# A change to a kernel

A Trainium2 kernel in raw Bass. Each change is traced through the code before it is run; then its result is given, and at the end why.

## The inputs

From the reference program:

~~~python
kernel_name = 'mk_adj_preln_d2_adj_r2_c76716'
_drawn_inputs = setup_inputs
def setup_inputs(seed: int=0):
    np.random.seed(seed)
    _w = jnp.asarray
    def _rec_inputs():
        import jax
        import jax.numpy as jnp
        _gk = jax.random.key(seed)
        x = -0.000929 + 1 * jax.random.normal(jax.random.fold_in(_gk, 1), (4096, 128), jnp.float32)
        _a = jax.random.bernoulli(jax.random.fold_in(_gk, 2), 0.00195312, (4096, 4096))
        _a = jnp.logical_or(_a, jnp.swapaxes(_a, -1, -2))
        _a = jnp.logical_or(_a, jnp.eye(4096, dtype=bool))
        adj = _a.astype(jnp.int32)
        return (x, adj)
    x, adj = _rec_inputs()
    def _L0_gnn_setup():
        import jax, jax.numpy as jnp
        import numpy as np
        from jax import lax
        N = 4096
        D = 128
        CHUNK = 128
        key = jax.random.key(seed)
        k1, k2 = jax.random.split(key)
        x = jax.random.normal(k1, (N, D), dtype=jnp.float32)
        adj = jax.random.randint(k2, (N, N), 0, 2, dtype=jnp.int32)
        return {'x': x, 'adj': adj}
    _L0_gnn_all = _L0_gnn_setup()
    _L0_gnn_in = {k: v for k, v in _L0_gnn_all.items() if k in ()}
    del _L0_gnn_all
    def _L1_gnn_setup():
        import jax, jax.numpy as jnp
        import numpy as np
        N = 4096
        D_IN = 128
        D_OUT = 128
        ALPHA = 0.2
        NEG = -9000000000000000.0
        key = jax.random.key(seed)
        k1, k2, k3, k4 = jax.random.split(key, 4)
        input = jax.random.normal(k1, (N, D_IN), dtype=jnp.float32)
        adj = jax.random.randint(k2, (N, N), 0, 2, dtype=jnp.int32)
        lim_w = 1.414 * np.sqrt(6.0 / (D_IN + D_OUT))
        W = jax.random.uniform(k3, (D_IN, D_OUT), jnp.float32, -lim_w, lim_w)
        lim_a = 1.414 * np.sqrt(6.0 / (2 * D_OUT + 1))
        a = jax.random.uniform(k4, (2 * D_OUT, 1), jnp.float32, -lim_a, lim_a)
        return {'input': input, 'adj': adj, 'W': W, 'a': a}
    _L1_gnn_all = _L1_gnn_setup()
    _L1_gnn_in = {k: v for k, v in _L1_gnn_all.items() if k in ('W', 'a')}
    del _L1_gnn_all
    return {'x': x, 'adj': adj, 'L1_gnn_W': _L1_gnn_in['W'], 'L1_gnn_a': _L1_gnn_in['a']}
def setup_inputs(seed=0):
    import zlib
    import numpy as np
    out = dict(_drawn_inputs(seed))
    spreads = {}
    factors = {}
    for name, (base, spread) in spreads.items():
        noise = np.random.default_rng([zlib.crc32(name.encode()), seed]).standard_normal(out[name].shape)
        drawn = base * np.exp(spread * noise) if base else spread * noise
        out[name] = jnp.asarray(drawn.astype(out[name].dtype))
    for name, factor in factors.items():
        out[name] = (out[name] * factor).astype(out[name].dtype)
    return out
~~~

## The kernel

This version passes the check below. Parts that the changes do not touch are left out, as marked.

~~~python
import math
import concourse.bass as bass
from concourse import mybir
from contextlib import ExitStack
F32, F16, I32 = mybir.dt.float32, mybir.dt.float16, mybir.dt.int32
ALU, ACT, AX = mybir.AluOpType, mybir.ActivationFunctionType, mybir.AxisListType
P = 128
N = 4096
D = 128
C = N // P
TI = 512
TILES = N // TI
ROWS = TI // P
PAIR = 2
STEPS = C // PAIR
UNIT = 4
UNITS = STEPS // UNIT
UCOLS = UNIT * PAIR * P
W = PAIR * TI
MARK = 1024.0
HSCALE = 4096.0
ONE_BITS = 15360.0
QUAD = 4
SUBSETS = 1 << QUAD
GROUPS = C // QUAD
WORDS = GROUPS * P
SLOTS = 8
FETCHES = 6
NG = 4
MID = 64.5
EPS = 1e-5
FAR = 2.0 ** 93
ALPHA = 0.2
TINY = 1e-18
STEEP_LOG = 32.0
STEEP = math.exp(STEEP_LOG)
def gnn_two_layers(nc, x, adj, w, a, out):
    ctx = ExitStack()
    with ctx:
        def sb(name, shape, dt, at=None):
            return (at or ctx).enter_context(nc.sbuf_tensor(name, shape, dt))
        ident_h = sb("ident_h", [P, P], F16)
        ident32 = sb("ident32", [P, P], F32)
        order_w = sb("order_w", [P, P], F16)
        x_rows = x.rearrange("(c p) d -> p c d", p=P)
        out_rows = out.rearrange("(c p) d -> p c d", p=P)
        edge_units = nc.dram_tensor("edge_units", (TILES * UNITS * P, UNIT * W), F16).ap()
        subset_max = nc.dram_tensor("subset_max", (SUBSETS * WORDS, D), F32).ap()
        w_in, x1_in = ctx.enter_context(nc.semaphore("w_in")), ctx.enter_context(nc.semaphore("x1_in"))
        w_sb = sb("w_sb", [P, D + 1], F32)
        a12 = sb("a12", [P, 2], F32)
        x1 = sb("x1", [P, C, D], F32)
        with ExitStack() as maxima:
            best = sb("best", [P, N], F32, maxima)
            left = sb("left", [P, C, D], F32, maxima)
            entry = sb("entry", [P, C, FETCHES], I32, maxima)
            found = sb("found", [P, NG, FETCHES, D], F32, maxima)
            with ExitStack() as layer0:
                h_hi = sb("h_hi", [P, C, D], F16, layer0)
                h_lo = sb("h_lo", [P, C, D], F16, layer0)
                bit_w = sb("bit_w", [P, QUAD, P], F16, layer0)
                word = sb("word", [P, GROUPS, P], F16, layer0)
                layers(nc, adj, x_rows, w, a, edge_units, subset_max, out_rows, w_sb, a12, w_in, x1, x1_in, h_hi, h_lo, ident_h, ident32, order_w, bit_w, word,
                       best, left, entry, found)
def wait_apart(eng, sem, value, passed):
    eng.wait_ge(sem, value)
    eng.sem_inc(passed, 1)
def layers(nc, adj, x_rows, w, a, edge_units, subset_max, out_rows, w_sb, a12, w_in, hs, x1_in, h_hi, h_lo, ident_h, ident32, order_w, bit_w, word,
           best, left, entry, found):
    ctx = ExitStack()
    with ctx:
        sb = lambda name, shape, dt: ctx.enter_context(nc.sbuf_tensor(name, shape, dt))
        ps = lambda name, shape, dt: ctx.enter_context(nc.psum_tensor(name, shape, dt))
        sem = lambda name: ctx.enter_context(nc.semaphore(name))
        PAIRS = TILES * STEPS
        LAG = 6
        RESTS = 6
        KEEP = 2
        KEPT = 3
        STAGES = 4
        LOADS = PAIRS // KEEP
        AHEAD = 4
        KCOLS = KEEP * PAIR * P
# ... lines 84 to 86 left out
        depth = sb("depth", [P, 4, W], F16)
        first = sb("first", [P, 4, W], F16)
        second = sb("second", [P, 4, W], F16)
        rest = sb("rest", [P, RESTS, W], F16)
        acc = sb("acc", [P, 2, W], F32)
        keys = sb("keys", [P, 2, ROWS, WORDS], F32)
# ... lines 93 to 101 left out
        flip_ps, flip_i, key_ps = late_ps[:, 0:TI].bitcast(F16), late_ps[:, 0:TI].bitcast(I32), late_ps[:, TI:W]
        HALF = C // 2
        EIGHTH = C // 8
        QUARTER = C // 4
# ... lines 106 to 108 left out
        diff_i, diff = lent[:, WORDS:WORDS + P].bitcast(I32), lent[:, WORDS + P:WORDS + 2 * P]
        x_stats = lent[:, WORDS + 2 * P:WORDS + 2 * P + 6 * C].rearrange("p (c s) -> p c s", s=6)
        x_mom = lent[:, WORDS + 4 * P:WORDS + 4 * P + 2 * C].rearrange("p (c s) -> p c s", s=2)
        x_std, x_rstd, x_eps = lent[:, WORDS + 5 * P:WORDS + 5 * P + C], lent[:, WORDS + 6 * P:WORDS + 6 * P + C], lent[:, WORDS + 7 * P:WORDS + 7 * P + 1]
        x_in = [sem(f"x_in{i}") for i in range(4)]
        iotas, x_var, x_root, x_step = sem("iotas"), sem("x_var"), sem("x_root"), sem("x_step")
        hs_ready, hi_ready, lo_ready = sem("hs_ready"), sem("hi_ready"), sem("lo_ready")
        lo_first = sem("lo_first")
        landed = [sem(f"landed{i}") for i in range(STAGES)]
        kept = [sem(f"kept{i}") for i in range(KEPT)]
        consts_made = sem("consts_made")
        flipped, edge_ready, ordered = sem("flipped"), sem("edge_ready"), sem("ordered")
        first_ready, depth_ready, second_ready, rest_ready = sem("first_ready"), sem("depth_ready"), sem("second_ready"), sem("rest_ready")
        picked, raised = sem("picked"), sem("raised")
        digested, keyed, folded = sem("digested"), sem("keyed"), sem("folded")
        topped, entry_ready, halved, reduced = sem("topped"), sem("entry_ready"), sem("halved"), sem("reduced")
        gathered = [[sem(f"gathered{i}_{k}") for k in range(2)] for i in range(NG)]
        chained, cleared = sem("subset_joined"), sem("subset_cleared")
        saved = [sem(f"saved{i}") for i in range(4)]
        saved_one = sem("saved_one")
        over_ready = sem("over_ready")
        again_go, again_in, again_sel, again_pick, again_max = (sem("again_" + e) for e in ("go", "in", "sel", "pick", "max"))
        apart_pe, apart_dve, apart_sp = (sem("apart_" + e) for e in ("pe", "dve", "sp"))
        anew_x, anew_rows, anew_mom, anew_std, anew_scaled, anew_h, anew_col, anew_moved, anew_step = (
            sem("anew_" + e) for e in ("x", "rows", "mom", "std", "scaled", "h", "col", "moved", "step"))
        CHAINS = ((3, 1, 2), (7, 3, 4), (15, 7, 8), (11, 3, 8), (5, 1, 4), (13, 5, 8), (6, 2, 4), (14, 6, 8), (9, 1, 8), (10, 2, 8), (12, 4, 8))
        SINGLES = {1: 0, 2: 1, 4: 2, 8: 3}
        subset_rows = subset_max.rearrange("(m p g) d -> m p g d", p=P, g=GROUPS)
        one_of = lambda b: hs.rearrange("p (g b) d -> p b g d", b=QUAD)[:, b, :, :]
        spare = lambda i: keys[:, 1, i, :].rearrange("p (g d) -> p g d", d=D)
        slot_of = {m: i % 4 for i, (m, _, _) in enumerate(CHAINS)}
        many_of = lambda m: one_of(SINGLES[m]) if m in SINGLES else spare(slot_of[m])
        GR = C // ROWS
        LAST = GR - 1
        PARTS = ((0, 1), (1, 2), (2, 4), (4, 6), (6, LAST), (LAST, GR))
        TRIO = 3
        ORDER = [(q, c) for lo, hi in ((0, 2),) + PARTS[2:] for q in range(TRIO) for c in range(lo * ROWS, hi * ROWS)]
        ORDER += [(q, c) for q in range(TRIO, TILES) for c in range(C)]
        PLACE = {at: n for n, at in enumerate(ORDER)}
        ENDS = [PLACE[q, C - 1] for q in range(TILES)]
        LOADED = list(dict.fromkeys(q * UNITS + c // (UNIT * PAIR) for q, c in ORDER))
        UNIT_AT = {m: k for k, m in enumerate(LOADED)}
        UNIT_END = [max(n for n, (q, c) in enumerate(ORDER) if q * UNITS + c // (UNIT * PAIR) == m) for m in LOADED]
        HALVED = (PAIRS - 1 - STEPS - 2 - LAG) // QUAD + 1
        EDGES = 4
        WEIGHTS = 6
        ALL = TILES * C
        PER = UNIT * PAIR
        x1, h, h_t = hs, left, best
# ... lines 158 to 166 left out
        def carve(cols):
            marks[0] += cols
            return room[:, marks[0] - cols:marks[0]]
# ... lines 170 to 178 left out
        APART = TI // 2
        THIRD = 136
# ... lines 181 to 215 left out
        with nc.Block() as block:
            @block.sync
            def _(sp):
                def load(n):
                    q, u = n // (STEPS // KEEP), n % (STEPS // KEEP)
                    sp.dma_start(stage[:, n % STAGES, :, :],
                                 adj[q * TI:(q + 1) * TI, u * KCOLS:(u + 1) * KCOLS].rearrange("(r p) j -> p r j", p=P)).then_inc(landed[n % STAGES], 16)
                def keep(n):
                    at, m = n % KEPT * KEEP, n * KEEP // UNIT
                    to = n * KEEP % UNIT * W
                    sp.wait_ge(edge_ready, (n + 1) * KEEP)
                    sp.dma_start(edge_units[m * P:(m + 1) * P, to:to + KEEP * W],
                                 edge_t[:, at:at + KEEP, :].rearrange("p s n -> p (s n)")).then_inc(kept[n % KEPT], 16)
                for i in range(4):
                    sp.dma_start(xs[:, i * QUARTER:(i + 1) * QUARTER, :], x_rows[:, i * QUARTER:(i + 1) * QUARTER, :]).then_inc(x_in[i], 16)
                for n in range(STAGES):
                    load(n)
                sp.dma_start(w_sb[:, 0:D], w).then_inc(w_in, 16)
                sp.dma_start(a12[:, 0:1], a[0:D, :]).then_inc(w_in, 16)
                sp.dma_start(a12[:, 1:2], a[D:2 * D, :]).then_inc(w_in, 16)
                for n in range(LOADS):
                    if n + STAGES < LOADS:
# ... lines 238 to 240 left out
                    if n == UNITS * 4:
                        sp.wait_ge(chained, len(CHAINS))
                        sp.wait_ge(saved_one, 64)
                        sp.dma_start(hs[:, :, :], x_rows).then_inc(x1_in, 16)
                for i in range(KEPT):
                    sp.wait_ge(kept[i], 16 * len(range(i, LOADS, KEPT)))
                for m in range(EDGES):
                    sp.wait_ge(flipped, (LOADS - STAGES + m + 1) * KEEP)
                    at = LOADED[m]
                    sp.dma_start(units[:, m, :], edge_units[at * P:(at + 1) * P, :]).then_inc(edge_in[m], 16)
                for m in range(EDGES, TILES * UNITS):
                    at = LOADED[m]
                    sp.wait_ge(made, UNIT_END[m - EDGES] + 1)
                    sp.dma_start(units[:, m % EDGES, :], edge_units[at * P:(at + 1) * P, :]).then_inc(edge_in[m % EDGES], 16)
                q = TILES - 1
                sp.wait_ge(last_done, 1)
                sp.dma_start(out_rows[:, q * ROWS:(q + 1) * ROWS, :], low[:, q % 2, :, :]).then_inc(last_stored, 16)
                sp.wait_ge(last_stored, 16)
                sp.wait_ge(stored[0], 16 * (TILES // 2))
# ... lines 260 to 262 left out
                with sp.If(redo > 0):
                    sp.dma_start(hs[:, :, :], x_rows).then_inc(anew_x, 16)
                    with sp.Fori(0, TILES) as q:
                        with sp.Fori(0, UNITS) as u:
                            with sp.Fori(0, UNIT * PAIR) as k:
                                wait_apart(sp, again_go, (q * UNITS + u) * (UNIT * PAIR) + k + 1, apart_sp)
                                sp.dma_start(edge_t[:, 0, 0:TI], edge_units[bass.ds((q * UNITS + u) * P, P), bass.ds(k * TI, TI)]).then_inc(again_in, 16)
                    with sp.Fori(0, C) as r:
                        wait_apart(sp, redo_go, r + 1, passed_sp)
                        sp.dma_start(rows_i, adj[bass.ds(r * P, P), :]).then_inc(redo_in, 16)
                        wait_apart(sp, redo_done, r + 1, passed_sp)
                        sp.dma_start(out_rows[:, bass.ds(r, 1), :], low[:, 0, 0:1, :]).then_inc(redo_out, 16)
                    sp.wait_ge(redo_out, 16 * C)
                sp.end_ifs()
            @block.gpsimd
            def _(pool):
# ... lines 279 to 281 left out
                for i in range(2, 8):
                    pool.wait_ge(hi_ready, i // 2 + 1)
                    part = slice(i * EIGHTH, (i + 1) * EIGHTH)
                    nc.gpsimd.tensor_tensor(h_lo[:, part, :], hs[:, part, :], h_hi[:, part, :], ALU.subtract).then_inc(lo_ready, 1)
                pool.wait_ge(hs_ready, 4)
                for m, b in SINGLES.items():
# ... lines 288 to 298 left out
                for n in range(C):
                    if n == LAST * ROWS - 2:
                        pool.wait_ge(folded, LAST)
                        pool.wait_ge(w_in, 48)
                        nc.gpsimd.tensor_scalar(a_wide[:, D:2 * D], ones[:, :], a12[:, 0:1], None, ALU.mult).then_inc(wide_made, 1)
                        nc.gpsimd.tensor_scalar(a_wide[:, 0:D], ones[:, :], a12[:, 1:2], None, ALU.mult).then_inc(wide_made, 1)
                    pool.wait_ge(entry_ready, n + 1)
                    if n >= NG:
                        pool.wait_ge(reduced, n - NG + 1)
                    for s in range(FETCHES):
                        if n < LAST * ROWS - 1:
                            pool.wait_ge(raised, 2 * (STEPS + 2 + QUAD * n) + 4 + s)
                        else:
                            b, t = (n, s - 2) if s >= 2 else (n - 1, FETCHES + s - 2)
# ... lines 313 to 315 left out
                def cut(q):
# ... lines 317 to 319 left out
                    al, ll = att[:, q % 2, :, :], low[:, q % 2, :, :]
                    nc.gpsimd.tensor_scalar(ll, al, 0.0, None, ALU.min).then_inc(low_made, 1)
                    nc.gpsimd.tensor_scalar(al, al, 0.0, -1.0, ALU.max, ALU.add).then_inc(kept_made, 1)
                    pool.wait_ge(kept_made, q + 1)
                    nc.gpsimd.tensor_tensor(al, al, x1[:, q * ROWS:(q + 1) * ROWS, :], ALU.add).then_inc(summed_up, 1)
                    pool.wait_ge(summed_up, q + 1)
                    pool.wait_ge(low_exp, q + 1)
                    nc.gpsimd.tensor_tensor(ll, ll, al, ALU.add).then_inc(finished, 1)
                    pool.wait_ge(finished, q + 1)
                    nc.gpsimd.dma_start(out_rows[:, q * ROWS:(q + 1) * ROWS, :], ll).then_inc(stored[q % 2], 16)
                for q in range(TILES - 1):
                    cut(q)
            @block.scalar
            def _(act):
                def edges(g):
                    act.wait_ge(flipped, g + 1)
                    n = g // KEEP
                    if g % KEEP == 0 and n >= KEPT:
                        act.wait_ge(kept[n % KEPT], 16 * (n // KEPT))
                    nc.scalar.activation(edge_t[:, g % (KEPT * KEEP), :].bitcast(I32), flip_i[:, :], ACT.Copy, scale=ONE_BITS).then_inc(edge_ready, 1)
                def select(g):
                    act.wait_ge(ordered, g + 1)
                    if g >= 4:
                        act.wait_ge(picked, 2 * g - 7)
                        act.wait_ge(second_ready, g // 2 - 1)
                        act.wait_ge(rest_ready, g // 2 - 1)
                    nc.scalar.activation(first[:, g % 4, :], order_ps[:, :], ACT.Relu, scale=-1.0, bias=1.0 - MARK).then_inc(first_ready, 1)
                    nc.scalar.activation(depth[:, g % 4, :], order_ps[:, :], ACT.Abs, bias=MARK - MID).then_inc(depth_ready, 1)
                def key(n):
                    q, g = n // GROUPS, n % GROUPS
                    if n == GROUPS:
                        for i in range(4):
                            act.wait_ge(saved[i], 48)
                    if g == 0 and q >= 2:
                        act.wait_ge(topped, ROWS * (q - 1))
                    act.wait_ge(digested, 2 * n + 2)
                    nc.scalar.activation(keys[:, q % 2, :, g * P:(g + 1) * P], key_ps[:, :].rearrange("p (r w) -> p r w", w=P), ACT.Copy).then_inc(keyed, 1)
                def spread(i):
                    half = slice(i * HALF, (i + 1) * HALF)
                    act.wait_ge(x_var, i + 1)
                    nc.scalar.activation(x_std[:, half], x_mom[:, half, 1], ACT.Sqrt, bias=x_eps).then_inc(x_root, 1)
                def high(i):
                    part = slice(i * QUARTER, (i + 1) * QUARTER)
                    act.wait_ge(hs_ready, i + 1)
                    nc.scalar.activation(h_hi[:, part, :], hs[:, part, :], ACT.Copy).then_inc(hi_ready, 1)
                def move(g):
                    act.wait_ge(col_put, g + 1)
                    nc.scalar.activation(group(h_t, g), col_ps(g)[:, :], ACT.Copy).then_inc(col_took, 1)
                def root(i):
                    lo, hi = PARTS[i]
                    act.wait_ge(mom_made, i + 1)
                    nc.scalar.activation(std[:, lo * ROWS:hi * ROWS], mom[:, lo * ROWS:hi * ROWS, 1], ACT.Sqrt, bias=eps[:, :]).then_inc(std_made, 1)
                def normalise(i):
                    lo, hi = PARTS[i]
                    act.wait_ge(scaled, i + 1)
                    for g in range(lo, hi):
                        for c in range(g * ROWS, (g + 1) * ROWS):
                            nc.scalar.activation(h[:, c, :], x1[:, c, :], ACT.Relu, scale=rstd[:, c:c + 1], bias=shift[:, c:c + 1]).then_inc(h_made, 1)
                        if g > lo:
                            move(g - 1)
# ... lines 380 to 388 left out
                select(1)
                edges(3)
                select(2)
                high(2)
                high(3)
                for g in range(PAIRS):
                    if g % 2 == 0 and g >= 4:
                        key(g // 2 - 2)
                    if g + 3 < PAIRS:
                        select(g + 3)
                    if g + AHEAD < PAIRS:
                        edges(g + AHEAD)
                    if g == PAIRS - 4:
                        act.wait_ge(small_put, 1)
                        nc.scalar.activation(w_t[:, :], wt_ps, ACT.Copy).then_inc(small_took, 1)
                    if g == PAIRS - 3:
                        act.wait_ge(small_put, 2)
                        nc.scalar.activation(w_sb[:, D:D + 1], wa_ps[:, 0:1], ACT.Copy).then_inc(small_took, 1)
                        nc.scalar.activation(wa[:, :], wa_ps, ACT.Copy).then_inc(small_took, 1)
                    if g == PAIRS - 2:
                        root(0)
                        normalise(0)
                key(PAIRS // 2 - 2)
                move(0)
                root(1)
                key(PAIRS // 2 - 1)
                def curve(g):
                    act.wait_ge(wh_put, g + 1)
                    nc.scalar.activation(slope[:, g * ROWS:(g + 1) * ROWS], t_of(g), ACT.Exp, scale=1.0 - ALPHA, bias=shifts[:, 0:1])
                    nc.scalar.activation(gain[:, g * ROWS:(g + 1) * ROWS], t_of(g), ACT.Exp, scale=ALPHA, bias=shifts[:, 1:2]).then_inc(curves, 1)
                    nc.scalar.activation(wh[:, g * ROWS:(g + 1) * ROWS, D], t_of(g), ACT.Exp, scale=ALPHA, bias=shifts[:, 1:2]).then_inc(wh_last, 1)
                def bound(q):
                    if q >= 4:
                        act.wait_ge(made, ENDS[q - 4] + 1)
                    act.wait_ge(source_put, q + 1)
                    nc.scalar.activation(limit[:, q % 4, :], source_ps(q)[:, :], ACT.Exp, scale=ALPHA - 1.0, bias=shifts[:, 0:1]).then_inc(limited, 1)
                def gather_wh(g):
                    act.wait_ge(curves, g + 1)
                    for c in range(g * ROWS, (g + 1) * ROWS):
                        nc.scalar.activation(wh[:, c, 0:D], wh_of(g, c % ROWS), ACT.Copy, scale=gain[:, c:c + 1]).then_inc(wh_made, 1)
                def norm(q):
                    act.wait_ge(rden_made, q + 1)
                    if q >= 2:
                        act.wait_ge(finished, q - 1)
                    for b in range(ROWS):
                        r = q * ROWS + b
                        nc.scalar.activation(att[:, q % 2, b, :], out_ps(q, b)[:, 0:D], ACT.Copy, scale=rden[:, r:r + 1]).then_inc(normed, 1)
                    if q == TILES - 1:
                        act.wait_ge(last_low, 1)
                    else:
                        act.wait_ge(low_made, q + 1)
                    nc.scalar.activation(low[:, q % 2, :, :], low[:, q % 2, :, :], ACT.Exp).then_inc(low_exp, 1)
# ... lines 441 to 469 left out
                with act.If(redo > 0):
                    act.wait_ge(anew_mom, 1)
                    nc.scalar.activation(std, mom[:, :, 1], ACT.Sqrt, bias=eps[:, :]).then_inc(anew_std, 1)
                    act.wait_ge(anew_scaled, 1)
                    for c in range(C):
                        nc.scalar.activation(h[:, c, :], x1[:, c, :], ACT.Relu, scale=rstd[:, c:c + 1], bias=shift[:, c:c + 1]).then_inc(anew_h, 1)
                    for g in range(GR):
                        act.wait_ge(anew_col, g + 1)
                        nc.scalar.activation(group(h_t, g), banks[g][:, :], ACT.Copy).then_inc(anew_moved, 1)
                    for g in range(GR):
                        act.wait_ge(redo_put, 10 + g)
                        nc.scalar.activation(wh[:, g * ROWS:(g + 1) * ROWS, 0:D], banks[g][:, :].rearrange("p (c d) -> p c d", d=D), ACT.Copy).then_inc(redo_wh, 1)
                    with act.Fori(0, C) as r:
                        wait_apart(act, redo_shift, r + 1, passed_act)
                        nc.scalar.activation(score, score, ACT.Exp, bias=top[:, 1:2]).then_inc(redo_exp, 1)
                        wait_apart(act, redo_low, r + 1, passed_act)
                        nc.scalar.activation(low[:, 0, 0, :], low[:, 0, 0, :], ACT.Exp).then_inc(redo_lexp, 1)
                act.end_ifs()
            @block.tensor
            def _(pe):
# ... lines 490 to 503 left out
                def rank(g):
                    pe.wait_ge(edge_ready, g + 1)
                    if g >= 1:
                        pe.wait_ge(depth_ready, g)
                    for c in range(PAIR):
                        last = nc.tensor.matmul(order_ps[:, c * TI:(c + 1) * TI], order_w[:, :], edge_t[:, g % (KEPT * KEEP), c * TI:(c + 1) * TI],
                                                start=True, stop=True)
                    last.then_inc(ordered, 1)
                def pick(g, k):
                    p = g % STEPS
                    if k == 0:
                        pe.wait_ge(first_ready, g + 1)
                        if g < STEPS // 4:
                            pe.wait_ge(lo_first, 1)
                        elif g < STEPS:
                            pe.wait_ge(lo_ready, g * PAIR // EIGHTH - 1)
                    else:
                        pe.wait_ge(second_ready, g // 2 + 1)
                    if g >= 1:
                        pe.wait_ge(raised, 2 * (g - 1) + k + 1)
                    s = first[:, g % 4, :] if k == 0 else second[:, g % 4, :]
                    for c in range(PAIR):
                        for part, half_h in enumerate((h_hi, h_lo)):
                            last = nc.tensor.matmul(pick_ps[k][:, c * TI:(c + 1) * TI], half_h[:, p * PAIR + c, :],
                                                    s[:, c * TI:(c + 1) * TI], start=part == 0, stop=part == 1)
                    last.then_inc(picked, 1)
                def digest(n, half):
                    if half == 0:
                        pe.wait_ge(rest_ready, n + 1)
                        if n >= 1:
                            pe.wait_ge(keyed, n)
                        nc.tensor.matmul(key_ps[:, :], ones_h[0:1, :], word[0:1, n % GROUPS:n % GROUPS + 1, :].broadcast_to((1, ROWS, P)), start=True, stop=False)
                    for r in range(half * ROWS // 2, (half + 1) * ROWS // 2):
                        for b in range(QUAD):
                            g, c = 2 * n + b // PAIR, b % PAIR
                            last = nc.tensor.matmul(key_ps[:, r * P:(r + 1) * P], rest[:, g % RESTS, c * TI + r * P:c * TI + (r + 1) * P],
                                                    bit_w[:, b, :], start=False, stop=r == ROWS - 1 and b == QUAD - 1)
                    last.then_inc(digested, 1)
                def rows(g):
                    if g == 0:
                        pe.wait_ge(depth_ready, PAIRS)
                        pe.wait_ge(folded, 2)
                    elif g == 2:
                        pe.wait_ge(folded, 4)
                        pe.wait_ge(raised, 2 * PAIRS - 1)
                    elif g == 4:
                        pe.wait_ge(col_took, 4)
                    elif g == 5:
                        pe.wait_ge(limited, 3)
                    elif g == 6:
                        pe.wait_ge(col_took, 5)
                    elif g == LAST:
                        pe.wait_ge(folded, TILES)
                        pe.wait_ge(joined, LAST)
                    for c in range(ROWS):
                        last = nc.tensor.transpose(row_ps(g)[:, c * P:(c + 1) * P], best[:, (g * ROWS + c) * P:(g * ROWS + c + 1) * P], ident32[:, :])
                    last.then_inc(rows_put, 1)
# ... lines 561 to 575 left out
                def sources(q):
                    if q == 0:
                        pe.wait_ge(raised, 2 * PAIRS)
                    elif q == 1:
                        pe.wait_ge(limited, 1)
# ... lines 581 to 589 left out
                def project(g):
# ... lines 591 to 594 left out
                    elif g == 1:
                        pe.wait_ge(keyed, PAIRS // 2)
                    else:
                        pe.wait_ge(wh_made, g * ROWS)
# ... lines 599 to 630 left out
                for g in range(PAIRS):
# ... lines 632 to 636 left out
                    if g == PAIRS - 4:
                        pe.wait_ge(edge_ready, PAIRS)
                        pe.wait_ge(w_in, 48)
                        nc.tensor.transpose(wt_ps, w_sb[:, 0:D], ident32[:, :]).then_inc(small_put, 1)
                    if g == PAIRS - 3:
                        pe.wait_ge(small_took, 1)
# ... lines 643 to 656 left out
                pe.wait_ge(t_top, 1)
                nc.tensor.transpose(turn_ps, peaks[:, 0:1], ident32[:, :]).then_inc(t_turned, 1)
                pe.wait_ge(t_all, 1)
                nc.tensor.matmul(spread_ps, ones[0:1, :], peaks[0:1, 1:2], start=True, stop=True).then_inc(t_spread, 1)
# ... lines 661 to 735 left out
            def _(dve):
                V = nc.vector
                def chain(i):
                    m, part, bit = CHAINS[i]
                    if i >= 4:
                        dve.wait_ge(saved[i % 4], 16 * (i // 4))
                    if i:
                        dve.wait_ge(chained, i)
                    V.tensor_tensor(spare(i % 4), many_of(part), one_of(SINGLES[bit]), ALU.max).then_inc(chained, 1)
                def seconds(m):
                    at = 2 * m % 4
                    dve.wait_ge(depth_ready, 2 * m + 2)
                    if m >= 2:
                        dve.wait_ge(picked, 4 * (m - 1))
                    V.tensor_scalar(second[:, at:at + 2, :], depth[:, at:at + 2, :], MID - 1, None, ALU.is_equal).then_inc(second_ready, 1)
                def rests(m):
                    at, to = 2 * m % 4, 2 * m % RESTS
                    if 2 * m >= RESTS:
                        dve.wait_ge(digested, 2 * (m - RESTS // 2 + 1))
                    V.tensor_scalar(rest[:, to:to + 2, :], depth[:, at:at + 2, :], MID - 1.5, None, ALU.is_lt).then_inc(rest_ready, 1)
                def take(g, k):
                    q, p = g // STEPS, g % STEPS
                    dve.wait_ge(picked, 2 * g + k + 1)
                    if p == 0 and k == 0:
                        if q >= 2:
                            dve.wait_ge(folded, q - 1)
                        V.tensor_scalar(acc[:, q % 2, :], pick_ps[k][:, :], 0.0, None, ALU.max).then_inc(raised, 1)
                    else:
                        dve.wait_ge(raised, 2 * g + k)
                        V.tensor_tensor(acc[:, q % 2, :], pick_ps[k][:, :], acc[:, q % 2, :], ALU.max).then_inc(raised, 1)
                def fold(q):
                    dve.wait_ge(raised, 2 * (q + 1) * STEPS)
                    V.tensor_tensor(best[:, q * TI:(q + 1) * TI], acc[:, q % 2, 0:TI], acc[:, q % 2, TI:W], ALU.max).then_inc(folded, 1)
                def search(n):
                    dve.wait_ge(keyed, (n // ROWS + 1) * GROUPS)
                    V.max(tops[:, n, :], keys[:, n // ROWS % 2, n % ROWS, :]).then_inc(topped, 1)
                def name(n):
                    dve.wait_ge(topped, n + 1)
                    V.tensor_copy(entry[:, n, :], tops[:, n, 0:FETCHES]).then_inc(entry_ready, 1)
                def halve(n, i):
                    low, high = ((0, 3), (3, 6)) if i == 0 else ((0, 1), (1, 2)) if i == 1 else ((0, 1), (2, 3))
                    if i == 0:
                        for k in range(2):
                            dve.wait_ge(gathered[n % NG][k], 16 * FETCHES // 2 * (n // NG + 1))
                    else:
                        dve.wait_ge(halved, 2 * n + i)
                    low, high = found[:, n % NG, low[0]:low[1], :], found[:, n % NG, high[0]:high[1], :]
                    if i < 2:
                        V.tensor_tensor(low, low, high, ALU.max).then_inc(halved, 1)
                    else:
                        V.tensor_tensor(left[:, n:n + 1, :], low, high, ALU.max).then_inc(reduced, 1)
                steps = [0]
                def follow(ins):
                    steps[0] += 1
                    ins.then_inc(x_step, 1)
                    dve.wait_ge(x_step, steps[0])
                def x_stat(i):
                    for k in range(2 * i, 2 * i + 2):
                        dve.wait_ge(x_in[k], 16)
                        for c in range(k * QUARTER, (k + 1) * QUARTER):
                            last = V.bn_stats(x_stats[:, c, :], xs[:, c, :])
                    follow(last)
                def x_moments(i):
                    for c in range(i * HALF, (i + 1) * HALF):
                        last = V.bn_aggr(x_mom[:, c, :], x_stats[:, c, :])
                    last.then_inc(x_var, 1)
                def x_scale(i):
# ... lines 803 to 810 left out
                    for k in range(2 * i, 2 * i + 2):
                        if k == 3:
                            dve.wait_ge(hi_ready, 1)
                            V.tensor_tensor(h_lo[:, 0:QUARTER, :], hs[:, 0:QUARTER, :], h_hi[:, 0:QUARTER, :], ALU.subtract).then_inc(lo_first, 1)
                        for c in range(k * QUARTER, (k + 1) * QUARTER):
                            last = V.tensor_scalar(hs[:, c, :], xs[:, c, :], x_mom[:, c, 0:1], x_rstd[:, c:c + 1], ALU.subtract, ALU.mult)
                        last.then_inc(hs_ready, 1)
                V.memset(x_eps, EPS)
                V.memset(eps[:, :], EPS)
                V.memset(ones[:, :], 1.0)
                V.memset(ones_h[:, :], 1.0)
                dve.wait_ge(iotas, 1)
                follow(V.tensor_copy(diff, diff_i))
                V.tensor_scalar(ident_h[:, :], diff, 0.0, None, ALU.is_equal)
                follow(V.tensor_scalar(ident32[:, :], diff, 0.0, -MARK, ALU.is_equal, ALU.mult))
                follow(V.scalar_tensor_tensor(out=order_w[:, :], in0=diff, scalar=0.0, in1=ident32[:, :], op0=ALU.is_gt, op1=ALU.add))
                V.tensor_scalar(ident32[:, :], diff, 0.0, None, ALU.is_equal)
                for b in range(QUAD):
                    V.tensor_scalar(bit_w[:, b, :], diff, 0.0, float(WORDS << b), ALU.is_equal, ALU.mult)
                dve.wait_ge(iotas, 2)
                V.tensor_copy(word[:, :, :], word_i).then_inc(consts_made, 1)
                x_stat(0)
                x_moments(0)
                x_stat(1)
                x_moments(1)
                for i in range(2):
                    x_scale(i)
                dve.wait_ge(hs_ready, 4)
                count = [0]
                def link(ins):
                    count[0] += 1
                    ins.then_inc(step, 1)
                    dve.wait_ge(step, count[0])
                def merge(g):
                    dve.wait_ge(rows_put, g + 1)
                    dve.wait_ge(reduced, (g + 1) * ROWS)
                    lg = left[:, g * ROWS:(g + 1) * ROWS, :].rearrange("p c d -> p (c d)")
                    V.tensor_tensor(lg, row_ps(g)[:, :], lg, ALU.max).then_inc(joined, 1)
                def add(g):
                    dve.wait_ge(joined, g + 1)
                    xg = x1[:, g * ROWS:(g + 1) * ROWS, :].rearrange("p c d -> p (c d)")
                    lg = left[:, g * ROWS:(g + 1) * ROWS, :].rearrange("p c d -> p (c d)")
                    V.scalar_tensor_tensor(out=xg, in0=lg, scalar=1.0 / HSCALE, in1=xg, op0=ALU.mult, op1=ALU.add).then_inc(x1_made, 1)
                def stat(g):
                    dve.wait_ge(x1_made, g + 1)
                    for c in range(g * ROWS, (g + 1) * ROWS):
                        last = V.bn_stats(stats[:, c, :], x1[:, c, :])
                    link(last)
                def moments(i):
                    lo, hi = PARTS[i]
                    for c in range(lo * ROWS, hi * ROWS):
                        last = V.bn_aggr(mom[:, c, :], stats[:, c, :])
                    link(last)
                    V.sem_inc(mom_made, 1)
                def scales(i):
                    lo, hi = PARTS[i]
                    cut = lambda t: t[:, lo * ROWS:hi * ROWS]
                    mean, spread = mom[:, lo * ROWS:hi * ROWS, 0], mom[:, lo * ROWS:hi * ROWS, 1]
                    V.tensor_scalar(cut(var), spread, EPS, None, ALU.add)
                    dve.wait_ge(std_made, i + 1)
                    link(V.reciprocal(cut(rstd), cut(std)))
                    link(V.tensor_tensor(cut(square), cut(rstd), cut(rstd), ALU.mult))
                    link(V.tensor_tensor(cut(square), cut(square), cut(var), ALU.mult))
                    link(V.tensor_scalar(cut(square), cut(square), -0.5, 1.5, ALU.mult, ALU.add))
                    link(V.tensor_tensor(cut(rstd), cut(rstd), cut(square), ALU.mult))
                    V.scalar_tensor_tensor(out=cut(shift), in0=mean, scalar=-1.0, in1=cut(rstd), op0=ALU.mult, op1=ALU.mult).then_inc(scaled, 1)
                seconds(0)
                for g in range(PAIRS):
                    q, p = g // STEPS, g % STEPS
                    take(g, 0)
                    if g % 2 == 0:
                        rests(g // 2)
                    elif g + 1 < PAIRS:
                        seconds(g // 2 + 1)
                    if g == PAIRS - 2:
                        scales(0)
                    if g == PAIRS - 1:
                        stat(1)
                        moments(1)
                    take(g, 1)
                    if g < len(CHAINS):
                        chain(g)
                    if p == 0 and q >= 1:
                        fold(q - 1)
                    n, i = (g - STEPS - 2) // QUAD, (g - STEPS - 2) % QUAD
# ... lines 896 to 902 left out
                    if g == PAIRS - 3:
                        dve.wait_ge(x1_in, 16)
                        merge(0)
                        add(0)
# ... lines 907 to 912 left out
                def cap(q):
                    dve.wait_ge(limited, q + 1)
                    V.tensor_scalar(limit[:, q % 4, :], limit[:, q % 4, :], STEEP, None, ALU.min).then_inc(capped, 1)
                    dve.wait_ge(capped, q + 1)
                def weigh(n):
                    q, c = ORDER[n]
                    m, k = UNIT_AT[q * UNITS + c // PER], c % PER
                    if k == 0:
                        dve.wait_ge(edge_in[m % EDGES], 16 * (m // EDGES + 1))
                    if n >= WEIGHTS:
                        dve.wait_ge(mixed, n - WEIGHTS + 1)
                    V.scalar_tensor_tensor(out=weight[:, n % WEIGHTS, :], in0=limit[:, q % 4, :], scalar=slope[:, c:c + 1],
                                           in1=units[:, m % EDGES, k * TI:(k + 1) * TI], op0=ALU.max, op1=ALU.mult).then_inc(made, 1)
                def sums(q):
                    dve.wait_ge(mixed, ENDS[max(q, TRIO - 1)] + 1)
                    for b in range(ROWS):
                        r = q * ROWS + b
                        V.tensor_copy(den[:, r:r + 1], out_ps(q, b)[:, D:D + 1]).then_inc(den_made, 1)
                def invert(q):
                    dve.wait_ge(den_made, (q + 1) * ROWS)
                    V.reciprocal(rden[:, q * ROWS:(q + 1) * ROWS], den[:, q * ROWS:(q + 1) * ROWS]).then_inc(rden_made, 1)
# ... lines 934 to 939 left out
                dve.wait_ge(t_spread, 1)
                V.tensor_scalar(shifts[:, 1:2], spread_ps, -ALPHA, None, ALU.mult).then_inc(shifted, 1)
                V.tensor_scalar(shifts[:, 0:1], spread_ps, ALPHA - 1.0, None, ALU.mult).then_inc(shifted, 1)
                search(C - 4)
                name(C - 4)
                def join(n):
                    for i in range(3):
                        halve(n, i)
                dve.wait_ge(digested, PAIRS)
                for n in range(ALL):
                    q, c = ORDER[n]
# ... lines 951 to 996 left out
                    if n == 60:
                        dve.wait_ge(entry_ready, C)
                        V.tensor_reduce(over[:, 0:1], tops[:, :, FETCHES], AX.X, ALU.max).then_inc(topped, 1)
                        dve.wait_ge(topped, C + 1)
                        V.tensor_scalar(over[:, 1:2], over[:, 0:1], float(WORDS), None, ALU.is_ge).then_inc(over_ready, 1)
                    if n == 62:
                        join(C - 2)
# ... lines 1004 to 1033 left out
                link(V.scalar_tensor_tensor(out=least[:, 2:3], in0=peaks[:, 2:3], scalar=STEEP, in1=over[:, 1:2], op0=ALU.is_gt, op1=ALU.add))
                V.scalar_tensor_tensor(out=least[:, 1:2], in0=least[:, 0:1], scalar=TINY, in1=least[:, 2:3], op0=ALU.is_lt, op1=ALU.add).then_inc(least_made, 1)
                dve.wait_ge(finished, TILES - 2)
                dve.wait_ge(stored[q % 2], 16 * (q // 2))
                dve.wait_ge(normed, C)
                V.tensor_scalar(ll, al, 0.0, None, ALU.min).then_inc(last_low, 1)
                V.tensor_scalar(al, al, 0.0, -1.0, ALU.max, ALU.add).then_inc(last_sum, 1)
                dve.wait_ge(last_sum, 1)
# ... lines 1042 to 1051 left out
                with dve.If(redo > 0):
# ... lines 1053 to 1103 left out
                    STEPS_R = 8
# ... lines 1105 to 1133 left out
def kernel(x, adj, L1_gnn_W, L1_gnn_a):
# ... lines 1135 to 1139 left out
    for name, arr in (("x", x), ("adj", adj), ("w", L1_gnn_W), ("a", L1_gnn_a)):
        arr = np.ascontiguousarray(arr)
        arrays[name] = arr
        args.append(nc.dram_tensor(name, arr.shape, mybir.dt.from_np(arr.dtype), kind="ExternalInput").ap())
    out = nc.dram_tensor("out", (N, D), F32, kind="ExternalOutput").ap()
# ... lines 1145 to 1148 left out
~~~

## The check

Each version is built for the chip and then run in the instruction-level simulator with its race detector on. The run must end, and the outputs must be finite and agree with the reference within bounds. A version can fail by a data race, a semaphore race, a deadlock, NaN or inf, wrong values, a read of memory that it has not written, or a refusal by the build. The simulator fills memory that was never written with NaN and refuses most reads of bytes that still belong to an earlier tile.

## Change 1, to the kernel above

~~~diff
--- before.py
+++ after.py
@@ -59,13 +59,14 @@
                 h_hi = sb("h_hi", [P, C, D], F16, layer0)
                 h_lo = sb("h_lo", [P, C, D], F16, layer0)
                 bit_w = sb("bit_w", [P, QUAD, P], F16, layer0)
+                half_w = sb("half_w", [P, QUAD, P], F16, layer0)
                 word = sb("word", [P, GROUPS, P], F16, layer0)
-                layers(nc, adj, x_rows, w, a, edge_units, subset_max, out_rows, w_sb, a12, w_in, x1, x1_in, h_hi, h_lo, ident_h, ident32, order_w, bit_w, word,
+                layers(nc, adj, x_rows, w, a, edge_units, subset_max, out_rows, w_sb, a12, w_in, x1, x1_in, h_hi, h_lo, ident_h, ident32, order_w, bit_w, half_w, word,
                        best, left, entry, found)
 def wait_apart(eng, sem, value, passed):
     eng.wait_ge(sem, value)
     eng.sem_inc(passed, 1)
-def layers(nc, adj, x_rows, w, a, edge_units, subset_max, out_rows, w_sb, a12, w_in, hs, x1_in, h_hi, h_lo, ident_h, ident32, order_w, bit_w, word,
+def layers(nc, adj, x_rows, w, a, edge_units, subset_max, out_rows, w_sb, a12, w_in, hs, x1_in, h_hi, h_lo, ident_h, ident32, order_w, bit_w, half_w, word,
            best, left, entry, found):
     ctx = ExitStack()
     with ctx:
@@ -118,7 +119,8 @@
         kept = [sem(f"kept{i}") for i in range(KEPT)]
         consts_made = sem("consts_made")
         flipped, edge_ready, ordered = sem("flipped"), sem("edge_ready"), sem("ordered")
-        first_ready, depth_ready, second_ready, rest_ready = sem("first_ready"), sem("depth_ready"), sem("second_ready"), sem("rest_ready")
+        first_ready, depth_ready, second_ready = sem("first_ready"), sem("depth_ready"), sem("second_ready")
+        rest_even, rest_odd = sem("rest_even"), sem("rest_odd")
         picked, raised = sem("picked"), sem("raised")
         digested, keyed, folded = sem("digested"), sem("keyed"), sem("folded")
         topped, entry_ready, halved, reduced = sem("topped"), sem("entry_ready"), sem("halved"), sem("reduced")
@@ -131,6 +133,11 @@
         apart_pe, apart_dve, apart_sp = (sem("apart_" + e) for e in ("pe", "dve", "sp"))
         anew_x, anew_rows, anew_mom, anew_std, anew_scaled, anew_h, anew_col, anew_moved, anew_step = (
             sem("anew_" + e) for e in ("x", "rows", "mom", "std", "scaled", "h", "col", "moved", "step"))
+        def rest_done(eng, m):
+            if m % 2 == 0:
+                eng.wait_ge(rest_even, m // 2 + 1)
+            else:
+                eng.wait_ge(rest_odd, 2 * (m // 2 + 1))
         CHAINS = ((3, 1, 2), (7, 3, 4), (15, 7, 8), (11, 3, 8), (5, 1, 4), (13, 5, 8), (6, 2, 4), (14, 6, 8), (9, 1, 8), (10, 2, 8), (12, 4, 8))
         SINGLES = {1: 0, 2: 1, 4: 2, 8: 3}
         subset_rows = subset_max.rearrange("(m p g) d -> m p g d", p=P, g=GROUPS)
@@ -342,9 +349,19 @@
                     if g >= 4:
                         act.wait_ge(picked, 2 * g - 7)
                         act.wait_ge(second_ready, g // 2 - 1)
-                        act.wait_ge(rest_ready, g // 2 - 1)
+                        if (g // 2) % 2 == 0:
+                            act.wait_ge(rest_even, g // 4)
+                        else:
+                            act.wait_ge(rest_odd, 2 * (g // 4) - 1 + g % 2)
                     nc.scalar.activation(first[:, g % 4, :], order_ps[:, :], ACT.Relu, scale=-1.0, bias=1.0 - MARK).then_inc(first_ready, 1)
                     nc.scalar.activation(depth[:, g % 4, :], order_ps[:, :], ACT.Abs, bias=MARK - MID).then_inc(depth_ready, 1)
+                def later(g):
+                    m = g // 2
+                    to = g % RESTS
+                    act.wait_ge(depth_ready, g + 1)
+                    if 2 * m >= RESTS:
+                        act.wait_ge(digested, 2 * (m - RESTS // 2 + 1))
+                    nc.scalar.activation(rest[:, to, :], depth[:, g % 4, :], ACT.Sign, scale=-1.0, bias=MID - 1.5).then_inc(rest_odd, 1)
                 def key(n):
                     q, g = n // GROUPS, n % GROUPS
                     if n == GROUPS:
@@ -353,7 +370,8 @@
                     if g == 0 and q >= 2:
                         act.wait_ge(topped, ROWS * (q - 1))
                     act.wait_ge(digested, 2 * n + 2)
-                    nc.scalar.activation(keys[:, q % 2, :, g * P:(g + 1) * P], key_ps[:, :].rearrange("p (r w) -> p r w", w=P), ACT.Copy).then_inc(keyed, 1)
+                    nc.scalar.activation(keys[:, q % 2, :, g * P:(g + 1) * P], key_ps[:, :].rearrange("p (r w) -> p r w", w=P), ACT.Copy,
+                                         bias=(SUBSETS - 1) * WORDS / 2.0 if n % 2 else 0.0).then_inc(keyed, 1)
                 def spread(i):
                     half = slice(i * HALF, (i + 1) * HALF)
                     act.wait_ge(x_var, i + 1)
@@ -398,6 +416,8 @@
                         select(g + 3)
                     if g + AHEAD < PAIRS:
                         edges(g + AHEAD)
+                    if g // 2 % 2:
+                        later(g)
                     if g == PAIRS - 4:
                         act.wait_ge(small_put, 1)
                         nc.scalar.activation(w_t[:, :], wt_ps, ACT.Copy).then_inc(small_took, 1)
@@ -529,7 +549,7 @@
                     last.then_inc(picked, 1)
                 def digest(n, half):
                     if half == 0:
-                        pe.wait_ge(rest_ready, n + 1)
+                        rest_done(pe, n)
                         if n >= 1:
                             pe.wait_ge(keyed, n)
                         nc.tensor.matmul(key_ps[:, :], ones_h[0:1, :], word[0:1, n % GROUPS:n % GROUPS + 1, :].broadcast_to((1, ROWS, P)), start=True, stop=False)
@@ -537,7 +557,7 @@
                         for b in range(QUAD):
                             g, c = 2 * n + b // PAIR, b % PAIR
                             last = nc.tensor.matmul(key_ps[:, r * P:(r + 1) * P], rest[:, g % RESTS, c * TI + r * P:c * TI + (r + 1) * P],
-                                                    bit_w[:, b, :], start=False, stop=r == ROWS - 1 and b == QUAD - 1)
+                                                    (half_w if n % 2 else bit_w)[:, b, :], start=False, stop=r == ROWS - 1 and b == QUAD - 1)
                     last.then_inc(digested, 1)
                 def rows(g):
                     if g == 0:
@@ -752,7 +772,7 @@
                     at, to = 2 * m % 4, 2 * m % RESTS
                     if 2 * m >= RESTS:
                         dve.wait_ge(digested, 2 * (m - RESTS // 2 + 1))
-                    V.tensor_scalar(rest[:, to:to + 2, :], depth[:, at:at + 2, :], MID - 1.5, None, ALU.is_lt).then_inc(rest_ready, 1)
+                    V.tensor_scalar(rest[:, to:to + 2, :], depth[:, at:at + 2, :], MID - 1.5, None, ALU.is_lt).then_inc(rest_even, 1)
                 def take(g, k):
                     q, p = g // STEPS, g % STEPS
                     dve.wait_ge(picked, 2 * g + k + 1)
@@ -827,6 +847,7 @@
                 V.tensor_scalar(ident32[:, :], diff, 0.0, None, ALU.is_equal)
                 for b in range(QUAD):
                     V.tensor_scalar(bit_w[:, b, :], diff, 0.0, float(WORDS << b), ALU.is_equal, ALU.mult)
+                    V.tensor_scalar(half_w[:, b, :], diff, 0.0, (WORDS << b) / 2.0, ALU.is_equal, ALU.mult)
                 dve.wait_ge(iotas, 2)
                 V.tensor_copy(word[:, :, :], word_i).then_inc(consts_made, 1)
                 x_stat(0)
@@ -878,9 +899,9 @@
                 for g in range(PAIRS):
                     q, p = g // STEPS, g % STEPS
                     take(g, 0)
-                    if g % 2 == 0:
+                    if g % 4 == 0:
                         rests(g // 2)
-                    elif g + 1 < PAIRS:
+                    elif g % 2 and g + 1 < PAIRS:
                         seconds(g // 2 + 1)
                     if g == PAIRS - 2:
                         scales(0)
~~~

### Trace

1. Hunks in diff order.
 - `half_w` [P, QUAD, P] F16 is allocated in `layer0` and passed into `layers`.
 - Semaphore `rest_ready` is replaced by `rest_even` and `rest_odd`. Helper `rest_done(eng, m)` is added.
 - `select` on ACT gets a wait on `rest_even` or `rest_odd`.
 - New `later(g)` on ACT writes one `rest` slot from one `depth` slot with `Sign` and increments `rest_odd`.
 - `key` on ACT gets a bias for odd n.
 - The ACT loop calls `later(g)` when `g // 2 % 2`.
 - `digest` on PE waits through `rest_done` and uses `half_w` for odd n.
 - `rests` on DVE increments `rest_even`, `half_w` is filled on DVE, and the DVE loop calls `rests` only at `g % 4 == 0`.

2. Space and names. `half_w` costs 4*128*2 = 1024 bytes per partition.
 - `best`, `left`, `x1`: 49152. `entry`, `found`: 13056. `h_hi`, `h_lo`: 16384. `bit_w`, `word`: 3072. The identities, `order_w`, `w_sb`, `a12`: about 1550.
 - `depth`, `first`, `second`: 24576. `rest`: 12288. `acc`: 8192. `keys`: 32768. That makes about 161000.
 - `stage`, `edge_t` and the small tensors are declared in left-out lines. If `stage` holds 4*4*512 int32 and `edge_t` 6*1024 fp16, they add 45056, giving about 206100, plus the new 1024. The limit is about 212,800 bytes.
 The full total cannot be formed, so a small build risk stays. Every printed use of `rest_ready` is replaced.

3. Who writes `half_w` before its first read? DVE fills it from `diff` beside `bit_w`, before the instruction carrying `consts_made`. Its first reader is `digest(1, 0)`, which follows `digest(0, 0)` on PE. That one waited `rest_even >= 1`, incremented by `rests(0)`, a much later DVE instruction. The DVE queue is strict FIFO, and `half_w` precedes it. Ordered.

4. Are the new values equal to the old ones?
 - With an edge, `order_ps` is -1024 plus a count from 0 to 127, so `depth` = |count - 64.5|: 64.5, 63.5, 62.5, and so on down to 0.5, then up to 62.5.
 - Without an edge, depth is 959.5 or more.
 - The threshold `MID - 1.5` is 63.0, and no depth equals it, so `Sign(63 - depth)` is +1 exactly where `is_lt` gave 1, and -1 elsewhere. Zero never occurs.
 - Each ±1 is weighted 512, 1024, 2048 or 4096, all exact in fp16. The bias is 15*1024/2 = 7680. Half of (±1) summed plus 7680 equals the sum of bit * (1024 << b).
 - With no bits set, -7680 + 7680 = 0. With all set, 7680 + 7680 = 15360 = 15*1024. The word (below 1024) is an integer, so fp32 PSUM sums are exact.
 - Parity: `n % 2` picks `half_w` in `digest` and the bias in `key`; `later` runs for odd m = g // 2 = n. The three agree.
 `keys` therefore holds the numbers it held before.

5. Operand legality. `Sign` reads and writes fp16 SBUF with an immediate scale and bias; the `Relu` and `Abs` calls in `select` write fp16 SBUF with immediates too, but read `order_ps`. For `Copy` with a nonzero bias, the Trainium skill states that ACTIVATE computes `func(scale * in + bias)` and that adding a constant runs on this engine. It does not spell out builder handling of a bias on `Copy`. The PSUM read and SBUF fp32 write in `key` are unchanged in shape.

6. Semaphore counts on the PE side. `rests` runs at g = 0, 4, ..., 124, with m = 0, 2, ..., 62: 32 increments. For m = 62 `rest_done` waits 32. `later` runs at g = 2, 3, 6, 7, ..., 126, 127: 64 increments. For m = 1 the wait is 2 (g = 2 and 3); for m = 63 it is 64. All `rest_odd` increments come from ACT, a strict FIFO queue, and all `rest_even` ones from DVE, so each threshold has one meaning.

7. Is `depth` overwritten too early? `select(g)` reuses slot g % 4 of g - 4.
 - g = 4, 5: `rest_even >= 1`, which is `rests(0)`, covering slots 0 and 1.
 - g = 6: `2*1 - 1 + 0` = 1, which is `later(2)`. g = 7: 2, which is `later(3)`. g = 10: 3, which is `later(6)`.
 - g = 127: 2*31 - 1 + 1 = 62; `later(123)` is the 62nd.
 Issue order on ACT: `select(6)` comes in loop 3, after `later(2)` in loop 2; `select(7)` in loop 4, after `later(3)`. No self-wait can lock. The DVE reader `seconds` keeps `second_ready`.

8. Does `later` read a finished `depth`? It waits `depth_ready >= g + 1`; `select(g)` was issued three trips earlier, or in the prologue for the first ones. `rests(m)` itself has no such wait, but `seconds(m)` waited `2 * m + 2` earlier on DVE: for m = 2, `seconds(2)` at g = 3 precedes `rests(2)` at g = 4. The new `elif g % 2` keeps `seconds` on odd g only, up to `seconds(63)` at g = 125.

9. `rest` slot reuse. `later(g)` writes g % 6, last used by g - 6, in group m - 3. It waits `digested >= 2 * (m - 2)`, which is both halves of `digest(m - 3)`. For g = 6: 2, covering `digest(0)`, the readers of slots 0 and 1. For g = 8, `rests(4)` writes 2:4, last written by ACT for m = 1; `digested >= 4` covers `digest(1)`, which had waited on `rest_odd`. So ACT-to-DVE overwrites are ordered through PE.

10. Can the new ACT work lock against PE? Part of the PE loop is left out, so does `digest(n, 0)` for odd n now wait on something PE must still feed?
 - It needs `later(2n + 1)`, issued in ACT loop 2n + 1. It already waits `keyed >= n`, meaning `key(n - 1)`, issued at the head of ACT loop 2(n - 1) + 4 = 2n + 2, which is later on the same in-order queue.
 - Example n = 1: `later(3)` in loop 3, `key(0)` in loop 4. Example n = 63: `later(127)` in loop 127, `key(62)` after the loop.
 So PE already depended on ACT getting past that point.
 - The remaining wait in `later`, `digested >= 2*(m - 2)`, is weaker than one ACT has passed: in loop 2m, `key(m - 2)` first waits `digested >= 2m - 2`. For g = 126 that is 124 against 122.
 No cycle arises, wherever the left-out lines place `digest`.

11. The tail. At g = 126 `later(126)` precedes `root(0)` and `normalise(0)`, while `later(127)` follows them. `digest(63, 0)` needs `later(127)`, but `key(62)` also follows `normalise(0)`, so step 10 covers it. Could buffers reused after the loop be written while `later` reads? DVE waits `digested >= PAIRS` before `weigh`: 128 = 2*64, which implies `digest(63)` and with it every `later`. ACT's own reuse needs a covering wait too: `bound` waits `source_put`, which PE raises, likely after `digest(63)`. Lines carving `room` are left out; no printed line overwrites `depth` or `rest` earlier.

12. Weighing. The arithmetic is exact, the counts and slot reuse close, and no new wait exceeds one already implied. The riskiest new access is ACT's write of `rest` slots that PE reads; `eng.wait_ge(rest_odd, 2 * (m // 2 + 1))` and the `digested` wait in `later` close it. What remains is the unformed space total and the bias on `Copy`. The forecast is a pass.

Verdict before the run: it passes the check (chance of passing: 83 in 100).

### Result

The version passed the check. It also gave the right result on a Trainium2 chip.

## Why change 1 passed

A near version deadlocked:

~~~text
DeadlockException: Deadlock detected!
simulate(): machine quiescent with 10 timeline(s) still parked — deadlock:
  Core 0: ACT waits for an instruction of its own.
  The program has branches, so an instruction said to be still to come may never run.
  Core 0: ACT is stuck at I-1491 (Activation, kernel.py:353): rest_odd (Sem129) is 1 and must be >= 2. ACT I-1496 (Activation, kernel.py:361) would add 1, but comes 3 instructions after this wait, on the same engine; 62 more instructions would add to it.
[cut]
~~~

From that version to this one:

~~~diff
--- before.py
+++ after.py
@@ -350,5 +350,8 @@
                         act.wait_ge(picked, 2 * g - 7)
                         act.wait_ge(second_ready, g // 2 - 1)
-                        rest_done(act, g // 2 - 2)
+                        if (g // 2) % 2 == 0:
+                            act.wait_ge(rest_even, g // 4)
+                        else:
+                            act.wait_ge(rest_odd, 2 * (g // 4) - 1 + g % 2)
                     nc.scalar.activation(first[:, g % 4, :], order_ps[:, :], ACT.Relu, scale=-1.0, bias=1.0 - MARK).then_inc(first_ready, 1)
                     nc.scalar.activation(depth[:, g % 4, :], order_ps[:, :], ACT.Abs, bias=MARK - MID).then_inc(depth_ready, 1)
~~~

The place most easily broken is the reuse of `depth` in `select`. ACT now both reads `depth` slots, in `later`, and overwrites them, in `select`. The ACT loop issues `select(g + 3)` before `later(g)`, so a wait in `select` may only ask for `later` calls already issued.

For g = 6, in trip 3, `act.wait_ge(rest_odd, 2 * (g // 4) - 1 + g % 2)` asks for 1. That is `later(2)` from trip 2, the ACT reader of slot 2, which `select(6)` overwrites. For g = 7, in trip 4, it asks for 2, met by `later(3)` in trip 3.

The near version called `rest_done(act, g // 2 - 2)`, which for g = 6 asks for the whole group m = 1: `rest_odd` at 2. The second increment is `later(3)`, issued after `select(6)` in trip 3. The message shows this: I-1491 needs 2, the value is 1, and I-1496, 3 instructions later on ACT, would add it. Only the Relu, the Abs and the one activation of `edges(7)` come before `later(3)`. The 62 further increments complete the 64.

The deciding rule is the in-order ACT queue, which the Trainium skill calls strict FIFO: a wait cannot be met by a later instruction of its own queue. The full-group wait is safe in `digest`, since PE makes it and ACT can go on.

The trace in hindsight. Step 7 decided it: "`select(6)` comes in loop 3, after `later(2)` in loop 2" is exactly the order that the near version's wait violated, and its counts 1, 2, 3 and 62 recount correctly. Step 4 closes the arithmetic, and step 10 the PE side through the existing `keyed` wait. The build and run settle the doubts about total space and about a bias on `Copy`. Step 2 assumed the shapes of `stage` and `edge_t`, and step 3 assumed that `digest(1, 0)` follows `digest(0, 0)` on PE; both rest on left-out lines. Step 11 also left the `room` lines unread.

To carry over. When part of a job moves onto an engine that itself waits for that job, check for each wait that every increment it needs from that engine is issued earlier on that engine's queue. A count per group can ask for a member still to come even where a count per slot does not.
